# A change to a kernel

A Trainium2 kernel in raw Bass. Each change is traced through the code before it is run; then its result is given, and at the end why.

## The inputs

From the reference program:

~~~python
kernel_name = 'mk_flamingo_gated_d1_seqx_r4_47a221'
~~~

The reference program's inputs, by name, type and shape:

~~~text
x: float32 [8, 512, 256]
ctx_1024: float32 [8, 512, 256]
mask_Bx1x1xS2_ff0: float32 [8, 1, 1, 512]
g_xattn: float32 [1]
g_ffn: float32 [1]
L0_xattn_cq_w: float32 [256, 256]
L0_xattn_cq_b: float32 [256]
L0_xattn_ck_w: float32 [256, 256]
L0_xattn_ck_b: float32 [256]
L0_xattn_cv_w: float32 [256, 256]
L0_xattn_cv_b: float32 [256]
L0_xattn_co_w: float32 [256, 256]
L0_xattn_co_b: float32 [256]
L0_xattn_co_g: float32 [256]
L0_xattn_co_be: float32 [256]
L0_xattn_sq_w: float32 [256, 256]
L0_xattn_sq_b: float32 [256]
L0_xattn_sk_w: float32 [256, 256]
L0_xattn_sk_b: float32 [256]
L0_xattn_sv_w: float32 [256, 256]
L0_xattn_sv_b: float32 [256]
L0_xattn_so_w: float32 [256, 256]
L0_xattn_so_b: float32 [256]
L0_xattn_so_g: float32 [256]
L0_xattn_so_be: float32 [256]
L0_xattn_fi_w: float32 [256, 1024]
L0_xattn_fi_b: float32 [1024]
L0_xattn_fo_w: float32 [1024, 256]
L0_xattn_fo_b: float32 [256]
L0_xattn_fo_g: float32 [256]
L0_xattn_fo_be: float32 [256]
L0_ffn_rms_weight: float32 [256]
L0_ffn_gate_w: float32 [8, 256]
L0_ffn_w1: float32 [8, 896, 256]
L0_ffn_w2: float32 [8, 256, 896]
L0_ffn_w3: float32 [8, 896, 256]
~~~

## The kernel

This version passes the check below. Parts that the changes do not touch are left out, as marked.

~~~python
import concourse.bass as bass
from concourse import mybir
from contextlib import ExitStack
F32 = mybir.dt.float32
F32R = mybir.dt.float32r
BF16 = mybir.dt.bfloat16
U32 = mybir.dt.uint32
I32 = mybir.dt.int32
ALU = mybir.AluOpType
ACT = mybir.ActivationFunctionType
AX = mybir.AxisListType
P = 128
B, S, D = 8, 512, 256
H, DH = 16, 16
F = 1024
I = 896
NE = 8
QT = S // P
KD = D // P
KF = F // P
NP_ = H // 2
G = 4
# ... lines 23 to 28 left out
GT = 2
GR = GT * P
T = B * S
# ... lines 32 to 41 left out
MASK_ROW, MAX_ROW = 3 * DH, 3 * DH + 2
MAX_ROWS, SCORE_ROWS = MASK_ROW + 2, MAX_ROW + 2
STACKED = ((0, 1, 0), (0, 0, 1))
PERIOD_ITEMS = {0: [">k0"], 2: [">q0"], 4: ["<at3"], 6: ["<tb1"], 8: [">k1"], 10: ["<o0"],
                12: ["<o1"], 14: [">q1"], 16: ["at0"], 18: [">v0"], 20: [">v1"], 22: ["at1"],
                24: [">>in0"], 26: ["tb0"], 28: [">>in1"], 30: ["at2"]}
X_MOMENTS = {7: 0, 8: 1, 9: 2, 10: 3, 11: 4}
SUM_MOMENTS = {13: 0, 15: 1, 16: 2, 18: 3, 19: 4}
START_ITEMS = ["in0", "in1", "k0", "q0", "k1", "q1", "v0", "v1", ">in0", ">in1"]
START_MAXIMA = {"v1": range(0, 16), ">in1": range(16, LEAD)}
END_ITEMS = ["at3", "tb1", "o0", "o1"]
STAGED = ("in", "k", "q", "tb")
POOL_ITEMS = [">k0", ">q0", "<tb1", "max2", ">k1", ">>norm", "max3", ">q1", "<finish", ">max0",
              ">>ctx0", ">>ctx1", ">>in0", "tb0", ">>in1", ">>resid", ">max1"]
# ... lines 56 to 61 stand in the diff
def kind_of(name):
    name = name.strip("<>")
    return name[:-1] if name[-1].isdigit() else name
def present(name, before, after, after2):
    if name.startswith("<"):
        return bool(before)
    if name.startswith(">>"):
        if not after2:
            return False
        return after2[0] or kind_of(name) not in ("ctx", "norm")
    if name.startswith(">"):
        return bool(after)
    return True
def in_turn(slots, places):
# ... lines 76 to 96 left out
def split_products(hi_l, lo_l, hi_r, lo_r):
    return [(hi_l, hi_r), (hi_l, lo_r), (lo_l, hi_r)]
def attention_phase(nc, ctx, A, scratch):
    sb = lambda name, shape, dt=F32: ctx.enter_context(nc.sbuf_tensor(name, shape, dt))
    sem = lambda name: ctx.enter_context(nc.semaphore(name))
    ident = A["ident"]
    w_hi = sb("w_hi", [P, 8, KD, D], F32R)
    w_lo = sb("w_lo", [P, 8, KD, D], F32R)
    rows = {n: sb("row_" + n, [P, D]) for n in ATTN_ROWS}
    cols = sb("cols", [P, 6 * KD])
    col_of = lambda l, what, mt: cols[:, 6 * l + 2 * what + mt:6 * l + 2 * what + mt + 1]
    K, V, O = 1, 2, 3
    neg_half = sb("neg_half", [P, QT])
    kst = sb("kst", [P, 2, NP_, S], F32R)
    qst = sb("qst", [P, 2, NP_, S], F32R)
# ... lines 112 to 114 left out
    with nc.sbuf_tensor("w_raw", [P, 8, KD, D], F32) as w_raw, \
            nc.sbuf_tensor("v_bias", [P, 2 * KD, P], F32) as v_bias, \
            nc.sbuf_tensor("mask_raw", [B + 1, S], F32) as mask_raw, \
            nc.sbuf_tensor("mask_hi", [B + 1, S], F32R) as mask_hi, \
            nc.sbuf_tensor("mask_lo", [B + 1, S], F32R) as mask_lo, \
            nc.psum_tensor("folded", [P, 2, D], F32) as folded, \
# ... lines 121 to 142 left out
        def _(dve):
# ... lines 144 to 155 left out
            dve.scalar_tensor_tensor(mask_lo[:, :], mask_raw[:, :], 1 / SCALE,
                                     mask_hi[:, :].bitcast(F32), ALU.mult, ALU.subtract) \
# ... lines 158 to 165 left out
            for j in range(0, 8, 2):
                dve.wait_ge(hi_made, j + 1)
                dve.tensor_tensor(w_lo[:, j], w_raw[:, j], w_hi[:, j].bitcast(F32), ALU.subtract)
# ... lines 169 to 173 left out
        def _(pe):
            pe.wait_ge(spread, 2 * KD)
            for l in range(2):
                for k in range(KD):
                    ins = pe.matmul(folded[:, l], v_bias[:, KD * l + k], w_raw[:, 4 * l + O, k],
                                    start=k == 0, stop=k == KD - 1)
            ins.then_inc(fold_mm, 1)
        @block.gpsimd
        def _(pool):
# ... lines 183 to 186 left out
            for j in range(1, 8, 2):
                pool.wait_ge(hi_made, j + 1)
                pool.tensor_tensor(w_lo[:, j], w_raw[:, j], w_hi[:, j].bitcast(F32), ALU.subtract)
    parts = sb("parts", [P, 2, 2, S], F32R)
    staged = sb("staged", [P, STAGES, S])
    probs = A["spare"]
    a_hi = sb("a_hi", [P, KD, S], F32R)
    a_lo = sb("a_lo", [P, KD, S], F32R)
    ctx_hi = sb("ctx_hi", [P, KD, S], F32R)
    ctx_lo = sb("ctx_lo", [P, KD, S], F32R)
    c_hi = sb("c_hi", [P, KD, S], F32R)
    c_lo = sb("c_lo", [P, KD, S], F32R)
    x_tok = sb("x_tok", [P, KEPT, QT, D])
    ctx_t = sb("ctx_t", [P, KD, S])
    at_tok = sb("at_tok", [P, QT, P])
    sum_tok = sb("sum_tok", [P, QT, D])
    ev = sb("ev", [P, S])
# ... lines 204 to 210 left out
    ps = ctx.enter_context(nc.psum_tensor("ps", [P, 8, S], F32))
    SCORE, MAXIMA, OUT, MISC = 0, SCORE_BANKS, SCORE_BANKS + MAX_BANKS, SCORE_BANKS + MAX_BANKS + 1
# ... lines 213 to 230 left out
    o_mm, sum_made = sem("o_mm"), sem("sum_made")
# ... lines 232 to 265 left out
    with nc.Block() as block:
        @block.sync
        def _(sp):
            def load_x(u, cross, b):
                if u:
                    sp.wait_ge(x_in, 16 * u)
                if u >= KEPT:
                    sp.wait_ge(sum_made, 2 * (u - KEPT + 1))
# ... lines 274 to 281 left out
            def load_mask(u, par, cross, b):
# ... lines 283 to 289 left out
                for half in range(2):
                    row = BLOCK * half + MASK_ROW
                    sp.dma_start(kst[row:row + 2, par, :, :].bitcast(F32),
                                 src.to_broadcast([2, NP_, S])).then_inc(mask_in, 16)
# ... lines 294 to 384 left out
        def _(pool):
            def spread_row(name):
                return rows[name][:, :].unsqueeze(1).to_broadcast([P, QT, D])
# ... lines 388 to 392 left out
            def split(hi, lo, source, up, ups, hi_made, lo_made, count):
# ... lines 394 to 396 left out
                pool.tensor_tensor(lo, source, hi.bitcast(F32), ALU.subtract) \
                    .then_inc(lo_made, 1)
            def item(name, stage, u, cross, b):
# ... lines 400 to 429 left out
                elif kind == "norm":
                    root(0, x_var, x_root, b + 1)
                    for qt in range(QT):
                        x = x_tok[:, u % KEPT, qt]
                        pool.tensor_scalar(x, x, mv[:, 0, qt, 0:1], rstd[:, 0, qt:qt + 1],
                                           ALU.subtract, ALU.mult).then_inc(x_normed, 1)
# ... lines 436 to 440 left out
                elif kind == "finish":
                    root(1, t_var, t_root, u + 1)
                    for qt in range(QT):
                        pool.tensor_scalar(sum_tok[:, qt], sum_tok[:, qt], mv[:, 1, qt, 0:1],
                                           rstd[:, 1, qt:qt + 1], ALU.subtract, ALU.mult) \
# ... lines 446 to 483 left out
        def _(act):
            held = {}
            def up(ready, done, count, bank, stage, name, u, b, bias=None):
# ... lines 487 to 490 left out
                if bias is None:
                    act.activation(staged[:, stage], ps[:, bank], ACT.Copy).then_inc(done, 1)
                else:
                    act.activation(staged[:, stage], ps[:, bank], ACT.Identity, bias=bias) \
                        .then_inc(done, 1)
            def item(name, bank, stage, u, cross, b, par):
# ... lines 497 to 506 left out
                elif kind == "v":
                    act.wait_ge(v_mm, u * 2 + n + 1)
                    act.activation(vaug[:, par, 2 * n:2 * n + 2, :, 0:DH],
                                   ps[:, bank].rearrange("p (t h d) -> p t h d", t=2, d=DH),
                                   ACT.Copy).then_inc(v_made, 1)
# ... lines 512 to 518 left out
            def outputs(u, g):
                act.wait_ge(pv_mm, u * (NG * QT) + QT * g + QT)
                act.activation(ev[:, :], ps[:, OUT], ACT.Copy).then_inc(ev_made, 1)
# ... lines 522 to 526 left out
            def period(u, par, now, before, after, after2):
# ... lines 528 to 531 left out
                for s in range(SLOTS):
                    if s % 8 == 2 and (s > 8 or before):
                        outputs(u if s > 8 else u - 1, (s // 8 - 1) % NG)
                    for half in range(2):
# ... lines 536 to 539 left out
                        act.activation(probs[:, e % 8], ps[:, score_bank(e, par)], ACT.Exp,
# ... lines 541 to 554 left out
        def _(dve):
            def item(name, bank, u, cross, b, par):
                kind, n = kind_of(name), int(name[-1])
                bank += MISC
                if kind == "at":
                    dve.wait_ge(at_tr, u * NG + n + 1)
                    src = ps[:, bank].rearrange("p (q j d) -> p q j d", q=QT, j=G)
# ... lines 562 to 570 left out
                elif kind == "o":
# ... lines 572 to 576 left out
                    dve.tensor_tensor(sum_tok[:, 2 * n:2 * n + 2],
                                      ps[:, bank].rearrange("p (t d) -> p t d", t=2),
                                      x_tok[:, u % KEPT, 2 * n:2 * n + 2], ALU.add) \
                        .then_inc(sum_made, 1)
# ... lines 581 to 601 left out
            def sum_moments(step, u):
                if step == 0:
                    dve.wait_ge(sum_made, u * 2 + 2)
                    if u:
                        dve.wait_ge(t_aggr, u * QT)
                if step < QT:
                    spread(1, sum_tok, t_stats, step)
                else:
                    if u:
                        dve.wait_ge(t_normed, u * QT)
                    gather(1, t_stats, t_aggr, t_var, u)
            def reduce_max(u, m, par):
# ... lines 614 to 618 left out
                dve.tensor_reduce(nz[:, g % 2, place:place + 1], ps[:, max_bank(m, par)], AX.X,
# ... lines 620 to 636 left out
            def end(u, now):
# ... lines 638 to 640 left out
                for step in range(QT + 1):
                    sum_moments(step, u)
            def period(u, par, now, before, after, after2):
                banks = period_banks(before, after, after2)
                late = []
                for s in range(SLOTS):
# ... lines 647 to 655 left out
                    if before and s in SUM_MOMENTS:
                        sum_moments(SUM_MOMENTS[s], u - 1)
# ... lines 658 to 661 left out
        def _(pe):
            taken = {n: [] for n in range(MISC_BANKS)}
            def frees(name, u, b):
                kind, n = kind_of(name), int(name[-1])
                return {"in": lambda: (in_up, u * KD + n + 1),
# ... lines 667 to 671 left out
                        "o": lambda: (sum_made, u * 2 + n + 1)}[kind]()
            def turn(bank, src, mt):
                for qt in range(QT):
                    ins = pe.transpose(ps[:, bank, qt * P:(qt + 1) * P],
                                       src[:, qt, mt * P:(mt + 1) * P], ident[:, :])
                return ins
            def product(out, left, right):
                terms = [t for ls, rs in zip(left, right) for t in split_products(*ls, *rs)]
                for n, (l_, r_) in enumerate(terms):
                    ins = pe.matmul(out, l_, r_, start=n == 0, stop=n == len(terms) - 1)
                return ins
            def item(name, place, u, cross, b):
# ... lines 684 to 697 left out
                elif kind in ("k", "q"):
# ... lines 699 to 705 left out
                    product(ps[:, bank], [w("qk".index(kind), k, c) for k in range(KD)],
                            [(side[0][:, k], side[1][:, k]) for k in range(KD)]).then_inc(qk_mm, 1)
                elif kind == "v":
                    for t in range(2):
                        c = slice((2 * n + t) * P, (2 * n + t + 1) * P)
                        ins = product(ps[:, bank, t * D:(t + 1) * D],
                                      [(key_side[0][:, k, c], key_side[1][:, k, c]) for k in range(KD)],
                                      [w(V, k, slice(0, D)) for k in range(KD)])
                    ins.then_inc(v_mm, 1)
                elif kind == "at":
                    pe.wait_ge(ev_made, u * NG + n + 1)
                    for qt in range(QT):
                        ins = pe.transpose(ps[:, bank, qt * P:(qt + 1) * P],
                                           ev[:, qt * P:(qt + 1) * P], ident[:, :])
                    ins.then_inc(at_tr, 1)
# ... lines 721 to 723 left out
                elif kind == "o":
                    if n == 0:
                        pe.wait_ge(c_lo_made, u * KD + KD)
                    for t in range(2):
                        c = slice((2 * n + t) * P, (2 * n + t + 1) * P)
                        ins = product(ps[:, bank, t * D:(t + 1) * D],
                                      [(c_hi[:, k, c], c_lo[:, k, c]) for k in range(KD)],
                                      [w(O, k, slice(0, D)) for k in range(KD)])
                    ins.then_inc(o_mm, 1)
            def maximum(u, m, par):
# ... lines 734 to 745 left out
                pe.matmul(ps[:, max_bank(m, par)], queries[:, qt], kst[block, par, pair, :],
                          start=True, stop=True).then_inc(max_mm, 1)
            def score(u, e, par):
# ... lines 749 to 754 left out
                pe.matmul(ps[:, score_bank(e, par)], kst[block, par, pair, kt * P:(kt + 1) * P],
                          qst[block, par, pair, :], start=True, stop=True).then_inc(score_mm, 1)
            def values(u, g, kt, par):
# ... lines 758 to 763 left out
                for j in range(G):
                    ins = pe.matmul(ps[32 * j:32 * j + 32, OUT], vaug[:, par, kt, G * g + j],
                                    probs[:, (4 * kt + j) % 8], start=kt == 0, stop=kt == QT - 1,
                                    tile_position=(0, 32 * j))
                ins.then_inc(pv_mm, 1)
# ... lines 769 to 805 left out
def gelu_phase(nc, ctx, A, scratch):
    sb = lambda name, shape, dt=F32: ctx.enter_context(nc.sbuf_tensor(name, shape, dt))
    sem = lambda name: ctx.enter_context(nc.semaphore(name))
# ... lines 809 to 812 left out
    fo_hi = sb("fo_hi", [P, KF, D], F32R)
    fo_lo = sb("fo_lo", [P, KF, D], F32R)
    gate_hi = sb("gate_hi", [P, KD, NE], F32R)
    gate_lo = sb("gate_lo", [P, KD, NE], F32R)
    rows = {n: sb("row_" + n, [P, D]) for n in GELU_ROWS}
    fi_b = sb("fi_b", [P, KF])
    neg_half = sb("neg_half2", [P, 2 * QT])
    before = sb("before", [P, P], BF16)
    ones_sq = sb("ones_sq", [P, P], BF16)
    gate_raw = sb("gate_raw", [P, KD, NE])
    g_raw = sb("g_raw", [P, 2])
    fi_col = lambda mt: fi_b[:, mt:mt + 1]
    fi_raw, fo_raw = A["fi_raw"], A["fo_raw"]
    x2_tok = sb("x2_tok", [P, 3, QT, D])
    x_tok = sb("gx_tok", [P, 2, QT, D])
    s_tok = sb("s_tok", [P, QT, D])
    hn_tok = sb("hn_tok", [P, 2, QT, DX])
    a_hi = sb("g_hi", [P, 2, KD, S], F32R)
    a_lo = sb("g_lo", [P, 2, KD, S], F32R)
# ... lines 832 to 839 stand in the diff
    s_rstd = sb("s_rstd", [P, QT])
    y_var = sb("y_var", [P, 2, QT])
    y_rstd = sb("y_rstd", [P, 2, QT])
    coef = sb("coef", [P, 3, QT])
    settled = sb("g_settled", [P, 1])
    logits = sb("logits", [P, QT, NE])
    max8 = sb("max8", [P, QT, 8])
    idx8 = sb("idx8", [P, QT, 8], U32)
    onehot = sb("onehot", [P, 2, QT, NE])
    weighed = sb("weighed", [P, 2, QT, NE])
    place = sb("place", [P, QT, NE])
    chosen_f = sb("chosen_f", [P, QT, 2])
    slot_f = sb("slot_f", [P, 2 * QT])
    picks = sb("picks", [P, QT, NE], BF16)
    slot_now = sb("slot_now", [P, 2, 2 * QT], U32)
# ... lines 855 to 860 stand in the diff
        sem(n) for n in ("rows_in", "fi_hi_made", "fi_lo_made", "fo_hi_made", "fo_lo_made"))
    gate_hi_made, gate_lo_made, zeroed, ones_made, iota_made, tanh_made, scaled = (
        sem(n) for n in ("gate_hi_made", "gate_lo_made", "zeroed", "ones_made", "iota_made",
                         "tanh_made", "scaled"))
    x2_in = [sem(f"x2_in{k}") for k in range(3)]
    x_in = [sem("gx_in0"), sem("gx_in1")]
    tr_in, a_hi_made, a_lo_made = sem("g_tr_in"), sem("a_hi_made"), sem("a_lo_made")
    res_made, base_made = sem("g_res_made"), sem("base_made")
    fi_mm, gelu_made, in_hi_made, fo_mm, fo_done = (
        sem(n) for n in ("fi_mm", "gelu_made", "gin_hi_made", "fo_mm", "fo_done"))
    lo_pool, lo_dve = sem("lo_pool"), sem("lo_dve")
    sum_made = sem("g_sum_made")
    s_stats, s_aggr, s_var_made, s_root, gained, y_made = (
        sem(n) for n in ("s_stats", "s_aggr", "s_var_made", "s_root", "gained", "y_made"))
# ... lines 875 to 891 left out
    with nc.Block() as block:
        @block.sync
        def _(sp):
            def load_x2(b):
                if b >= 3:
                    sp.wait_ge(sum_made, (b - 2) * QT)
                sp.dma_start(x2_tok[:, b % 3], scratch["x2"][b]).then_inc(x2_in[b % 3], 16)
# ... lines 899 to 902 left out
            def store(b):
                sp.wait_ge(out_made, (b + 1) * QT)
                sp.dma_start(scratch["out"][b * S:(b + 1) * S, :].rearrange("(p q) d -> p q d", q=QT),
# ... lines 906 to 926 left out
        def _(pool):
            def row(name):
                return rows[name][:, :].unsqueeze(1).to_broadcast([P, QT, D])
            def residual(b):
                pool.wait_ge(x2_in[b % 3], loads(b, 3))
                pool.wait_ge(tr_in, b * KD + KD)
                pool.tensor_tensor(x2_tok[:, b % 3], x2_tok[:, b % 3], row("fo_b"), ALU.add) \
# ... lines 934 to 938 left out
            def s_root_of(b):
                pool.wait_ge(s_var_made, b + 1)
                pool.tensor_tensor(s_rstd[:, :], s_var[:, :], neg_half[:, 0:QT], ALU.pow) \
                    .then_inc(s_root, 1)
# ... lines 943 to 947 left out
            def scatter(b):
# ... lines 949 to 951 left out
                pool.iota(hn_tok[:, k, :, ROW], pattern=[[1, QT]], base=b * S, channel_multiplier=QT,
# ... lines 953 to 969 left out
            pool.tensor_scalar(first_row[:, :], experts[:, :], float(CAP), 0.0, ALU.mult, ALU.add) \
                .then_inc(iota_made, 1)
            pool.wait_ge(fo_hi_made, 1)
            pool.tensor_tensor(fo_lo[:, :, :], fo_raw[:, :, :], fo_hi[:, :, :].bitcast(F32),
                               ALU.subtract).then_inc(fo_lo_made, 1)
            pool.wait_ge(rows_in, 16 * n_rows)
            pool.wait_ge(tanh_made, 1)
            for n in ("fo_g", "fo_be"):
                pool.tensor_scalar(rows[n][:, :], rows[n][:, :], tanh_g[:, 0:1], 0.0, ALU.mult,
                                   ALU.add).then_inc(scaled, 1)
            pool.wait_ge(scaled, 2)
            def period(i, gelu, first, second, following):
                for s in range(KF):
                    if gelu and s == 1:
# ... lines 984 to 997 stand in the diff
            run(pool, period)
            for k in range(2):
                pool.wait_ge(scattered[k], scatters(B - 2 + k))
        @block.scalar
        def _(act):
            def high(dst, bank, done, ready, count, **scale):
                act.wait_ge(ready, count)
                act.activation(dst, ps[:, bank], ACT.Copy, **scale).then_inc(done, 1)
            def high_in(b, mt):
                high(a_hi[:, b % 2, mt], in_bank(b, mt), a_hi_made, tr_in, b * KD + mt + 1)
            def high_hn(b, mt):
                high(hn_hi[:, mt], BANK[f"hn{mt}"], hn_hi_made, tr_hn, b * KD + mt + 1,
                     scale=rms_col[:, mt:mt + 1])
            def output(b):
# ... lines 1012 to 1018 left out
            act.activation(fi_hi[:, :, :], fi_raw[:, :, :], ACT.Copy).then_inc(fi_hi_made, 1)
            high_in(0, 0)
            high_in(0, 1)
            act.wait_ge(rows_in, 16 * n_rows)
            act.activation(tanh_g[:, :], g_raw[:, :], ACT.Tanh).then_inc(tanh_made, 1)
            act.wait_ge(tanh_made, 1)
            act.activation(half_g[:, :], tanh_g[:, 1:2], ACT.Copy, scale=0.5)
            act.activation(gate_hi[:, :, :], gate_raw[:, :, :], ACT.Copy).then_inc(gate_hi_made, 1)
            def period(i, gelu, first, second, following):
                for s in range(KF):
                    if gelu:
                        act.wait_ge(fi_mm, i * KF + s + 1)
                        n, m = i * KF + s - 4, (s - 4) % KF
                        if n >= 0:
                            done = n // KF
                            if m in POOL_LO:
                                act.wait_ge(lo_pool, done * len(POOL_LO) + POOL_LO.index(m) + 1)
                            else:
                                act.wait_ge(lo_dve, done * len(DVE_LO) + DVE_LO.index(m) + 1)
# ... lines 1038 to 1057 stand in the diff
            def low_in(b, mt):
                dve.wait_ge(a_hi_made, b * KD + mt + 1)
                dve.tensor_tensor(a_lo[:, b % 2, mt], ps[:, in_bank(b, mt)],
                                  a_hi[:, b % 2, mt].bitcast(F32), ALU.subtract).then_inc(a_lo_made, 1)
            def low_hn(b, mt):
                dve.wait_ge(hn_hi_made, b * KD + mt + 1)
                dve.scalar_tensor_tensor(hn_lo[:, mt], ps[:, BANK[f"hn{mt}"]],
                                         rms_col[:, mt:mt + 1], hn_hi[:, mt].bitcast(F32),
# ... lines 1066 to 1080 stand in the diff
                    dve.wait_ge(made, b * QT + qt + 1)
                    dve.bn_stats(stats[:, n, qt], src[:, qt]).then_inc(in_stats, 1)
                dve.wait_ge(in_stats, (b + 1) * QT)
                dve.tensor_copy(settled[:, :], stats[:, n, 0, 0:1])
                for qt in range(QT):
                    dve.bn_aggr(mv[:, n, qt], stats[:, n, qt]).then_inc(in_aggr, 1)
                dve.wait_ge(in_aggr, (b + 1) * QT)
            def layer_moments(b):
                moments(0, s_tok, sum_made, s_stats, s_aggr, b)
                dve.tensor_scalar(s_var[:, :], mv[:, 0, :, 1], LN_EPS, None, ALU.add) \
                    .then_inc(s_var_made, 1)
                dve.wait_ge(scaled, 2)
                for qt in range(QT):
                    dve.scalar_tensor_tensor(s_tok[:, qt], s_tok[:, qt], mv[:, 0, qt, 0:1],
                                             rows["fo_g"][:, :], ALU.subtract, ALU.mult) \
                        .then_inc(gained, 1)
            def gated_sum(b):
                dve.wait_ge(s_root, b + 1)
                dve.wait_ge(base_made, b + 1)
                for qt in range(QT):
                    dve.wait_ge(gained, b * QT + qt + 1)
                    dve.scalar_tensor_tensor(x_tok[:, b % 2, qt], s_tok[:, qt], s_rstd[:, qt:qt + 1],
                                             x_tok[:, b % 2, qt], ALU.mult, ALU.add) \
                        .then_inc(y_made, 1)
            def sum_moments(b):
                moments(1, x_tok[:, b % 2], y_made, y_stats, y_aggr, b)
                dve.tensor_scalar(y_var[:, 0], mv[:, 1, :, 1], LN_EPS, None, ALU.add) \
                    .then_inc(y_var_made, 1)
                dve.tensor_scalar(y_var[:, 1], mv[:, 1, :, 1], 1.0 + RMS_EPS, RMS_EPS * LN_EPS,
                                  ALU.mult, ALU.add).then_inc(y_var_made, 1)
            def hidden(b):
                k = b % 2
                dve.wait_ge(y_root, b + 1)
                if b >= 2:
                    dve.wait_ge(scattered[b % 2], scatters(b - 2))
                for qt in range(QT):
                    dve.tensor_scalar(hn_tok[:, k, qt, 0:D], x_tok[:, k, qt], mv[:, 1, qt, 0:1],
                                      y_rstd[:, 1, qt:qt + 1], ALU.subtract, ALU.mult) \
                        .then_inc(hn_made, 1)
                if b:
                    dve.wait_ge(out_made, b * QT)
                dve.tensor_scalar(coef[:, 0], y_rstd[:, 0], tanh_g[:, 1:2], None, ALU.mult) \
                    .then_inc(coef_step, 1)
                dve.wait_ge(coef_step, 3 * b + 1)
                dve.scalar_tensor_tensor(coef[:, 1], coef[:, 0], -1.0, mv[:, 1, :, 0], ALU.mult,
                                         ALU.mult).then_inc(coef_step, 1)
                dve.tensor_scalar(coef[:, 2], coef[:, 0], 1.0, None, ALU.add).then_inc(coef_step, 1)
            def route_to_picks(b):
                k, n = b % 2, [0]
                def link(ins):
                    n[0] += 1
                    ins.then_inc(route, 1)
                def settle():
                    dve.wait_ge(route, b * ROUTE_STEPS + n[0])
                dve.wait_ge(lg_mm, b + 1)
                link(dve.tensor_copy(logits[:, :, :], ps[:, BANK["lg"], 0:QT * NE]
                                     .rearrange("p (q e) -> p q e", q=QT)))
                settle()
                dve.tensor_copy(settled[:, :], logits[:, 0, 0:1])
                for qt in range(QT):
                    link(dve.max(max8[:, qt], logits[:, qt]))
                settle()
                dve.tensor_copy(settled[:, :], max8[:, 0, 0:1])
                for qt in range(QT):
                    link(dve.max_index(idx8[:, qt], max8[:, qt], logits[:, qt]))
                settle()
                if b >= 2:
                    dve.wait_ge(scattered[b % 2], scatters(b - 2))
                link(dve.tensor_tensor(hn_tok[:, k, :, GAP], max8[:, :, 0], max8[:, :, 1],
                                       ALU.subtract))
                link(dve.tensor_copy(chosen_f[:, :, :], idx8[:, :, 0:2]))
                link(dve.tensor_copy(hn_tok[:, k, :, FIRST], idx8[:, :, 0]))
                link(dve.tensor_copy(running[:, 0], running[:, QT]))
                settle()
                for s in range(2):
                    link(dve.tensor_tensor(
                        onehot[:, s], experts[:, :].unsqueeze(1).to_broadcast([P, QT, NE]),
                        chosen_f[:, :, s].unsqueeze(2).to_broadcast([P, QT, NE]), ALU.is_equal))
                settle()
                dve.tensor_tensor(picks[:, :, :], onehot[:, 0], onehot[:, 1], ALU.add) \
                    .then_inc(picks_made, 1)
                return n[0]
            def route_to_slots(b, begun):
                n = [begun]
                def link(ins):
                    n[0] += 1
                    ins.then_inc(route, 1)
                    dve.wait_ge(route, b * ROUTE_STEPS + n[0])
                dve.wait_ge(rank_mm, b + 1)
                ranks = ps[:, BANK["rank"]]
                for qt in range(QT):
                    link(dve.tensor_tensor(running[:, qt + 1], ranks[:, (QT + qt) * NE:(QT + qt + 1) * NE],
                                           running[:, qt], ALU.add))
                link(dve.tensor_tensor(place[:, :, :],
                                       ranks[:, 0:QT * NE].rearrange("p (q e) -> p q e", q=QT),
                                       running[:, 0:QT], ALU.add))
                link(dve.tensor_tensor(place[:, :, :], place[:, :, :],
                                       first_row[:, :].unsqueeze(1).to_broadcast([P, QT, NE]),
                                       ALU.add))
                for s in range(2):
                    link(dve.tensor_tensor(weighed[:, s], onehot[:, s], place[:, :, :], ALU.mult))
                link(dve.tensor_reduce(slot_f[:, :], weighed[:, :, :, :].rearrange("p s q e -> p (s q) e"),
                                       AX.X, ALU.add))
                if b >= 2:
                    dve.wait_ge(scattered[b % 2], scatters(b - 2))
                dve.tensor_copy(slot_now[:, b % 2], slot_f[:, :]).then_inc(slots_made, 1)
                assert n[0] == ROUTE_STEPS, n[0]
            dve.memset(running[:, :, :], 0.0).then_inc(zeroed, 1)
            dve.wait_ge(A["gelu_weights_in"], 32)
            dve.tensor_copy(fo_hi[:, :, :], fo_raw[:, :, :]).then_inc(fo_hi_made, 1)
            dve.wait_ge(fi_hi_made, 1)
            dve.tensor_tensor(fi_lo[:, :, :], fi_raw[:, :, :], fi_hi[:, :, :].bitcast(F32),
                              ALU.subtract).then_inc(fi_lo_made, 1)
            low_in(0, 0)
            low_in(0, 1)
            dve.wait_ge(gate_hi_made, 1)
            dve.tensor_tensor(gate_lo[:, :, :], gate_raw[:, :, :], gate_hi[:, :, :].bitcast(F32),
                              ALU.subtract).then_inc(gate_lo_made, 1)
            dve.wait_ge(iota_made, 2)
            dve.wait_ge(zeroed, 1)
# ... lines 1201 to 1232 stand in the diff
            def turn(bank, src, mt):
                for qt in range(QT):
                    ins = pe.transpose(ps[:, bank, qt * P:(qt + 1) * P],
                                       src[:, qt, mt * P:(mt + 1) * P], ident[:, :])
                return ins
            def product(out, left, right):
                terms = [t for ls, rs in zip(left, right) for t in split_products(*ls, *rs)]
                for n, (l_, r_) in enumerate(terms):
                    ins = pe.matmul(out, l_, r_, start=n == 0, stop=n == len(terms) - 1)
                return ins
            def turn_in(b, mt):
                if mt == 0:
                    pe.wait_ge(x2_in[b % 3], loads(b, 3))
                if b:
                    pe.wait_ge(a_lo_made, b * KD + mt)
                turn(in_bank(b, mt), x2_tok[:, b % 3], mt).then_inc(tr_in, 1)
            def turn_hn(b, mt):
                if mt == 0:
                    pe.wait_ge(hn_made, b * QT + QT)
                    if b:
                        pe.wait_ge(slots_made, b)
                turn(BANK[f"hn{mt}"], hn_tok[:, b % 2, :, 0:D], mt).then_inc(tr_hn, 1)
            def second_product(b, mt):
                if b == 0 and mt == 0:
                    pe.wait_ge(fo_lo_made, 1)
                if mt in POOL_LO:
                    pe.wait_ge(lo_pool, b * len(POOL_LO) + POOL_LO.index(mt) + 1)
# ... lines 1260 to 1272 stand in the diff
                if mt < KF - 1:
                    ins.then_inc(fo_mm, 1)
            for mt in range(KD):
                turn_in(0, mt)
            def period(i, gelu, first, second, following):
                for s in range(KF):
                    if gelu:
                        if s == 0:
                            pe.wait_ge(a_lo_made, i * KD + KD)
                            if i == 0:
                                pe.wait_ge(fi_lo_made, 1)
                        if i * KF + s >= 2:
                            pe.wait_ge(gelu_made, i * KF + s - 1)
                        c = slice(s * P, (s + 1) * P)
# ... lines 1287 to 1300 stand in the diff
                        pe.wait_ge(hn_lo_made, b * KD + KD)
                        for qt in range(QT):
                            c = slice(qt * P, (qt + 1) * P)
                            ins = product(ps[:, BANK["lg"], qt * NE:(qt + 1) * NE],
# ... lines 1305 to 1311 stand in the diff
                            pe.wait_ge(ones_made, 4)
                        pe.wait_ge(picks_made, i - 1)
                        flat = picks[:, :, :].rearrange("p q e -> p (q e)")
                        pe.matmul(ps[:, BANK["rank"], 0:QT * NE], before[:, :], flat, start=True,
# ... lines 1316 to 1322 stand in the diff
    sb = lambda name, shape, dt=F32: ctx.enter_context(nc.sbuf_tensor(name, shape, dt))
    sem = lambda name: ctx.enter_context(nc.semaphore(name))
    ident, experts, running = A["ident"], A["experts"], A["running"]
    table = sb("table", [P, 2, STEPS], I32)
    half_g, rms_col = A["half_g"], A["rms_col"]
    expert_of = sb("expert_of", [P, STEPS])
    w_raw = sb("we_raw", [P, 3, KD * I])
    raw_in = [sem(f"raw_in{c}") for c in range(3)]
    counts_i = sb("counts_i", [P, NE], I32)
    zeros = sb("zeros", [P, GT, DX])
    ps = ctx.enter_context(nc.psum_tensor("ps_e", [P, 8, 512], F32))
    with nc.sbuf_tensor("steps_f", [P, STEPS], F32) as steps_f, \
            nc.sbuf_tensor("firsts", [P, NE], F32) as firsts, \
            nc.sbuf_tensor("need", [P, NE], F32) as need, \
# ... lines 1337 to 1339 left out
            nc.sbuf_tensor("found", [P, 6, STEPS], F32) as found, \
# ... lines 1341 to 1351 left out
        def _(dve):
            n = [0]
            def step(ins):
                n[0] += 1
                ins.then_inc(chain_sem, 1)
# ... lines 1357 to 1378 left out
            expert, begun, spare, inside, row = (found[:, m] for m in range(5))
# ... lines 1380 to 1384 left out
            step(dve.tensor_reduce(begun, by_step, AX.X, ALU.add))
            step(dve.tensor_tensor(inside, steps_f[:, :], begun, ALU.subtract))
# ... lines 1387 to 1393 left out
        def _(sp):
# ... lines 1395 to 1401 left out
            sp.dma_start(scratch["out"][T:T + GR, :].rearrange("(t p) d -> p t d", p=P),
                         zeros[:, :, 0:D]).then_inc(padded, 16)
            sp.wait_ge(table_made, 1)
            first = sp.value_load(table[0:1, 0, 0:1], min_val=0, max_val=NE - 1)
            for c in range(3):
                sp.dma_start(w_raw[:, c], A["experts_w"][bass.ds(first, 1), c]
# ... lines 1408 to 1422 left out
    eo = sb("eo_sb", [P, 2, GT, D])
# ... lines 1424 to 1439 left out
    OUT_BANK, X_BANK = UPS, 7
# ... lines 1441 to 1443 left out
    with nc.Block() as block:
# ... lines 1445 to 1465 left out
        def _(dve):
            def lo_of_w(n, k, c):
                dve.wait_ge(whi_made, n * 3 + c + 1)
                dve.tensor_tensor(w_lo[:, k, c], w_raw[:, c], w_hi[:, k, c].bitcast(F32),
                                  ALU.subtract).then_inc(wlo_made, 1)
            def lo_of_x(n, k, mt):
                dve.wait_ge(xhi_made, n * 2 + 2)
                dve.scalar_tensor_tensor(x_lo[:, k, mt], ps[:, X_BANK, mt * GR:(mt + 1) * GR], rms_col[:, mt:mt + 1],
                                         x_hi[:, k, mt].bitcast(F32), ALU.mult, ALU.subtract) \
                    .then_inc(xlo_made, 1)
            def side(i, n, k):
# ... lines 1477 to 1483 left out
                dve.scalar_tensor_tensor(sided[:, 1], sided[:, 0], 2.0, x_raw[:, k, :, GAP],
                                         ALU.mult, ALU.subtract).then_inc(share_side, 1)
# ... lines 1486 to 1495 left out
            def body(i, k, last):
                n = i * 2 + k
                for it in range(KI):
# ... lines 1499 to 1503 left out
                    dve.tensor_tensor(u_f[:, q % UPS], ps[:, q % UPS, GR:2 * GR], silu[:, q % UPS],
# ... lines 1505 to 1518 left out
        def _(pool):
# ... lines 1520 to 1534 left out
            def body(i, k, last):
                n = i * 2 + k
                for it in range(KI):
                    q = n * KI + it
                    pool.wait_ge(uhi_made, q + 1)
                    pool.tensor_tensor(u_lo[:, it], u_f[:, q % UPS], u_hi[:, it].bitcast(F32),
                                       ALU.subtract).then_inc(ulo_made, 1)
# ... lines 1542 to 1553 left out
        def _(act):
            def hi_of_w(n, k, c):
# ... lines 1556 to 1560 left out
                act.activation(w_hi[:, k, c], w_raw[:, c], ACT.Copy).then_inc(whi_made, 1)
            def hi_of_x(n, k, mt):
                act.wait_ge(xt_mm, n * 2 + 2)
                act.activation(x_hi[:, k, mt], ps[:, X_BANK, mt * GR:(mt + 1) * GR], ACT.Copy, scale=rms_col[:, mt:mt + 1]) \
                    .then_inc(xhi_made, 1)
            def hi_of_u(n, k, it):
# ... lines 1567 to 1569 left out
                act.activation(u_hi[:, it], u_f[:, (n * KI + it) % UPS], ACT.Copy) \
# ... lines 1571 to 1577 left out
            def put_out(n, k):
# ... lines 1579 to 1582 left out
                for t in range(GT):
                    act.activation(eo[:, k, t], ps[:, OUT_BANK + GT * k + t, 0:D], ACT.Copy,
# ... lines 1585 to 1589 left out
            def body(i, k, last):
                n = i * 2 + k
                for it in range(KI):
# ... lines 1593 to 1596 left out
                    act.activation(silu[:, q % UPS], ps[:, q % UPS, 0:GR], ACT.Silu) \
# ... lines 1598 to 1612 left out
        def _(pe):
            def turn_rows(i, n, k, mt):
# ... lines 1615 to 1618 left out
                for t in range(GT):
                    ins = pe.transpose(ps[:, X_BANK, mt * GR + t * P:mt * GR + (t + 1) * P],
                                       x_raw[:, k, t, mt * P:(mt + 1) * P], ident[:, :])
                ins.then_inc(xt_mm, 1)
            def up(n, k, it):
# ... lines 1624 to 1626 left out
                for c in range(2):
# ... lines 1628 to 1630 left out
                    terms = [t for kt in range(KD)
                             for t in split_products(cut(w_hi, kt), cut(w_lo, kt),
                                                     x_hi[:, k, kt], x_lo[:, k, kt])]
                    for m, (left, right) in enumerate(terms):
                        ins = pe.matmul(ps[:, q % UPS, c * GR:(c + 1) * GR], left, right, start=m == 0,
                                        stop=m == len(terms) - 1)
                    ins.then_inc(up_mm, 1)
            def down(n, k, it):
# ... lines 1639 to 1643 left out
                w2 = slice(it * D, (it + 1) * D)
                for t in range(GT):
                    rows = slice(t * P, (t + 1) * P)
                    terms = split_products(u_hi[:, it, rows], u_lo[:, it, rows],
                                           w_hi[:, k, 2, w2], w_lo[:, k, 2, w2])
                    for m, (left, right) in enumerate(terms):
                        ins = pe.matmul(ps[:, OUT_BANK + GT * k + t, 0:D], left, right, start=it == 0 and m == 0,
                                        stop=it == KI - 1 and m == len(terms) - 1)
                ins.then_inc(down_kt, 1)
# ... lines 1653 to 1667 left out
def build(nc, A, out):
    with ExitStack() as ctx:
        sb = lambda name, shape, dt=F32: ctx.enter_context(nc.sbuf_tensor(name, shape, dt))
        A["ident"] = sb("ident", [P, P])
        A["spare"] = sb("spare", [P, 8, S])
        A["fi_raw"] = A["spare"][:, 0:4].rearrange("p (k a) n -> p k (a n)", k=KD)
        A["fo_raw"] = A["spare"][:, 4:8].rearrange("p k (a n) -> p (k a) n", n=D)
# ... lines 1675 to 1682 left out
        x2 = nc.dram_tensor("x2", [B, P, QT, D], F32).ap()
        x1 = nc.dram_tensor("x1", [B, P, QT, D], F32).ap()
        parts = nc.dram_tensor("parts_kept", [2, KD, 2, P, S], F32).ap()
        maxima = nc.dram_tensor("maxima", [2, 2, P, QT * 32], F32).ap()
        masks = nc.dram_tensor("masks", [2, B + 1, S], F32).ap()
# ... lines 1688 to 1703 left out
def kernel(**inputs):
# ... lines 1705 to 1717 left out
    tokens = lambda a: np.asarray(a).reshape(B, QT, P, D).transpose(0, 2, 1, 3)
    give("x", tokens(inputs["x"]))
    give("ctx", np.asarray(inputs["ctx_1024"]).transpose(0, 2, 1).reshape(B, KD, P, S)
         .transpose(0, 2, 1, 3))
    give("mask", np.asarray(inputs["mask_Bx1x1xS2_ff0"]).reshape(B, S))
# ... lines 1723 to 1734 left out
    give("fi_b", X["fi_b"].reshape(KF, P).T)
# ... lines 1736 to 1739 left out
    out = nc.dram_tensor("out", [T + GR, D], F32, kind="ExternalOutput").ap()
    build(nc, A, out)
    r = run_bass_kernel_spmd(nc, [arrays], core_ids=[0])
    return r.results[0]["out"][:T].reshape(B, P, QT, D).transpose(0, 2, 1, 3).reshape(B, S, D)
~~~

## The check

Each version is built for the chip and then run in the instruction-level simulator with its race detector on. The run must end, and the outputs must be finite and agree with the reference within bounds. A version can fail by a data race, a semaphore race, a deadlock, NaN or inf, wrong values, a read of memory that it has not written, or a refusal by the build. The simulator fills memory that was never written with NaN and refuses most reads of bytes that still belong to an earlier tile. The race detector takes semaphore waits and drains, with what follows from them, as order. Queue order serves between TensorE's matmuls and transposes, except in the row-tile case below; on another engine it does not order a compute instruction's write after an earlier compute instruction's read, whatever the distance. It also counts as data races, when nothing orders them, two engines on one PSUM bank and 32-partition quadrant, reads included; two matmuls from different row tiles of one tiling mode into one bank and quadrant; and two Pool instructions in which different Q7 cores both read or both write the same 16 partitions, the cores being counted from each operand's start partition. A wait on an engine's compute instruction covers its earlier compute instructions. Most reads of SBUF or PSUM bytes last written under another tensor's name are refused, padding included.

## Change 1, to the kernel above

~~~diff
--- before.py
+++ after.py
@@ -56,6 +56,7 @@
 STAGES, KEPT = 3, 4
 POOL_LO, DVE_LO = (3, 4), (0, 1, 2, 5, 6, 7)
 ROUTE_STEPS = 24
+FO_LAG = 4
 UPS, LAG = 3, 4
 DX = D + 3
 GAP, FIRST, ROW = D, D + 1, D + 2
@@ -832,8 +833,8 @@
     hn_hi = sb("hn_hi", [P, KD, S], F32R)
     hn_lo = sb("hn_lo", [P, KD, S], F32R)
     gelu_out = sb("gelu_out", [P, 4, S])
-    in_hi = sb("gelu_hi", [P, 4, S], F32R)
-    in_lo = sb("gelu_lo", [P, 4, S], F32R)
+    in_hi = sb("gelu_hi", [P, KF, S], F32R)
+    in_lo = sb("gelu_lo", [P, KF, S], F32R)
     stats = sb("g_stats", [P, 2, QT, 6])
     mv = sb("g_mv", [P, 2, QT, 2])
     s_var = sb("s_var", [P, QT])
@@ -855,6 +856,8 @@
     ps = ctx.enter_context(nc.psum_tensor("ps_g", [P, 8, S], F32))
     FI, FO = 0, 2
     BANK = {"hn0": 6, "hn1": 7, "lg": 6, "rank": 6}
+    def fo_half(b, qt):
+        return ps[:, FO + qt, b % 2 * D:(b % 2 + 1) * D]
     def in_bank(b, mt):
         return 6 if b == 0 and mt else 7
     rows_in, fi_hi_made, fi_lo_made, fo_hi_made, fo_lo_made = (
@@ -984,14 +987,14 @@
                         residual(i)
                     if first and s == 2:
                         base(i - 1)
-                    if first and s == 3:
-                        s_root_of(i - 1)
                     if gelu and s in POOL_LO:
                         pool.wait_ge(in_hi_made, i * KF + s + 1)
-                        pool.tensor_tensor(in_lo[:, s % 4], gelu_out[:, s % 4],
-                                           in_hi[:, s % 4].bitcast(F32), ALU.subtract) \
+                        pool.tensor_tensor(in_lo[:, s], gelu_out[:, s % 4],
+                                           in_hi[:, s].bitcast(F32), ALU.subtract) \
                             .then_inc(lo_pool, 1)
-                    if first and s == 6:
+                    if first and s == 5:
+                        s_root_of(i - 1)
+                    if first and s == 7:
                         y_root_of(i - 1)
                     if second and s == 7:
                         scatter(i - 2)
@@ -1038,20 +1041,20 @@
                         act.activation(gelu_out[:, s % 4], ps[:, FI + s % 2], ACT.Gelu, bias=fi_col(s)) \
                             .then_inc(gelu_made, 1)
                         act.wait_ge(gelu_made, i * KF + s + 1)
-                        if n >= 0:
-                            if m == KF - 1:
-                                act.wait_ge(fo_done, QT * (n // KF + 1))
+                        if i:
+                            if s == KF - 1:
+                                act.wait_ge(fo_done, QT * i)
                             else:
-                                act.wait_ge(fo_mm, (KF - 1) * (n // KF) + m + 1)
-                        act.activation(in_hi[:, s % 4], gelu_out[:, s % 4], ACT.Copy) \
+                                act.wait_ge(fo_mm, (KF - 1) * (i - 1) + s + 1)
+                        act.activation(in_hi[:, s], gelu_out[:, s % 4], ACT.Copy) \
                             .then_inc(in_hi_made, 1)
                     if s == 1 and second:
                         for mt in range(KD):
                             high_hn(i - 2, mt)
                     if s == 2 and second:
                         output(i - 2)
-                    if s in (4, 6) and following:
-                        high_in(i + 1, (s - 4) // 2)
+                    if s in (3, 5) and following:
+                        high_in(i + 1, (s - 3) // 2)
             run(act, period)
         @block.vector
         def _(dve):
@@ -1066,15 +1069,15 @@
                                          ALU.mult, ALU.subtract).then_inc(hn_lo_made, 1)
             def low_slice(i, s):
                 dve.wait_ge(in_hi_made, i * KF + s + 1)
-                dve.tensor_tensor(in_lo[:, s % 4], gelu_out[:, s % 4],
-                                  in_hi[:, s % 4].bitcast(F32), ALU.subtract).then_inc(lo_dve, 1)
+                dve.tensor_tensor(in_lo[:, s], gelu_out[:, s % 4],
+                                  in_hi[:, s].bitcast(F32), ALU.subtract).then_inc(lo_dve, 1)
             def layer_sum(b):
                 dve.wait_ge(res_made, b + 1)
                 if b:
                     dve.wait_ge(y_made, b * QT)
                 for qt in range(QT):
                     dve.wait_ge(fo_done, b * QT + qt + 1)
-                    dve.tensor_tensor(s_tok[:, qt], ps[:, FO + qt, 0:D], x2_tok[:, b % 3, qt],
+                    dve.tensor_tensor(s_tok[:, qt], fo_half(b, qt), x2_tok[:, b % 3, qt],
                                       ALU.add).then_inc(sum_made, 1)
             def moments(n, src, made, in_stats, in_aggr, b):
                 for qt in range(QT):
@@ -1201,32 +1204,29 @@
             begun = [0]
             def period(i, gelu, first, second, following):
                 for s in range(KF):
-                    if s == 2:
-                        if second:
-                            for mt in range(KD):
-                                low_hn(i - 2, mt)
+                    if gelu and s in DVE_LO:
+                        low_slice(i, s)
+                    if s == 1 and second:
+                        for mt in range(KD):
+                            low_hn(i - 2, mt)
+                    if s == 3:
                         if first:
                             layer_sum(i - 1)
-                    if s == 3 and first:
-                        layer_moments(i - 1)
-                    if s == 4:
-                        if second:
-                            begun[0] = route_to_picks(i - 2)
-                        if first:
-                            gated_sum(i - 1)
+                            layer_moments(i - 1)
                         if following:
                             low_in(i + 1, 0)
-                    if s == 5 and first:
-                        sum_moments(i - 1)
-                    if s == 6:
-                        if second:
-                            route_to_slots(i - 2, begun[0])
+                    if s == 4 and second:
+                        begun[0] = route_to_picks(i - 2)
+                    if s == 5:
                         if following:
                             low_in(i + 1, 1)
                         if first:
-                            hidden(i - 1)
-                    if gelu and s in DVE_LO:
-                        low_slice(i, s)
+                            gated_sum(i - 1)
+                            sum_moments(i - 1)
+                    if s == 6 and second:
+                        route_to_slots(i - 2, begun[0])
+                    if s == 7 and first:
+                        hidden(i - 1)
             run(dve, period)
         @block.tensor
         def _(pe):
@@ -1260,13 +1260,13 @@
                 else:
                     pe.wait_ge(lo_dve, b * len(DVE_LO) + DVE_LO.index(mt) + 1)
                 for qt in range(QT):
-                    if mt == 0 and b:
-                        pe.wait_ge(sum_made, (b - 1) * QT + qt + 1)
+                    if mt == 0 and b >= 2:
+                        pe.wait_ge(sum_made, (b - 2) * QT + qt + 1)
                     c = slice(qt * P, (qt + 1) * P)
-                    terms = split_products(in_hi[:, mt % 4, c], in_lo[:, mt % 4, c], fo_hi[:, mt],
+                    terms = split_products(in_hi[:, mt, c], in_lo[:, mt, c], fo_hi[:, mt],
                                            fo_lo[:, mt])
                     for n, (left, right) in enumerate(terms):
-                        ins = pe.matmul(ps[:, FO + qt, 0:D], left, right, start=mt == 0 and n == 0,
+                        ins = pe.matmul(fo_half(b, qt), left, right, start=mt == 0 and n == 0,
                                         stop=mt == KF - 1 and n == len(terms) - 1)
                     if mt == KF - 1:
                         ins.then_inc(fo_done, 1)
@@ -1287,14 +1287,14 @@
                         product(ps[:, FI + s % 2], [(fi_hi[:, m, c], fi_lo[:, m, c]) for m in range(KD)],
                                 [(a_hi[:, i % 2, m], a_lo[:, i % 2, m]) for m in range(KD)]) \
                             .then_inc(fi_mm, 1)
-                    if s < 3 and first:
-                        second_product(i - 1, KF - 3 + s)
-                    if s >= 3 and gelu:
-                        second_product(i, s - 3)
+                    if s < FO_LAG and first:
+                        second_product(i - 1, KF - FO_LAG + s)
+                    if s >= FO_LAG and gelu:
+                        second_product(i, s - FO_LAG)
                     if s == 1 and second:
                         for mt in range(KD):
                             turn_hn(i - 2, mt)
-                    if s == 3 and second:
+                    if s == 2 and second:
                         b = i - 2
                         if b == 0:
                             pe.wait_ge(gate_lo_made, 1)
@@ -1305,7 +1305,7 @@
                                           [(hn_hi[:, m, c], hn_lo[:, m, c]) for m in range(KD)],
                                           [(gate_hi[:, m], gate_lo[:, m]) for m in range(KD)])
                         ins.then_inc(lg_mm, 1)
-                    if s == 4 and following:
+                    if s == 3 and following:
                         turn_in(i + 1, 0)
                     if s == 5 and second:
                         if i == 2:
@@ -1316,7 +1316,7 @@
                                   stop=True)
                         pe.matmul(ps[:, BANK["rank"], QT * NE:2 * QT * NE], ones_sq[:, :], flat,
                                   start=True, stop=True).then_inc(rank_mm, 1)
-                    if s == 6 and following:
+                    if s == 5 and following:
                         turn_in(i + 1, 1)
             run(pe, period)
 def expert_phase(nc, ctx, A, scratch):
~~~

### Trace

1. The hunks in order.
- `FO_LAG = 4` is new.
- `in_hi`, `in_lo` grow from 4 to KF = 8 slots.
- `fo_half(b, qt)` names columns 0:256 or 256:512 of PSUM bank `FO + qt` (banks 2 to 5), by parity of b.
- Pool: `in_lo[:, s]`; `s_root_of` moves to s = 5, `y_root_of` to s = 7.
- ScalarE: waits on `fo_done`/`fo_mm` recounted for 8 slots; `high_in` moves to s = 3, 5.
- VectorE: `low_slice` slots; `layer_sum` reads `fo_half`.
- VectorE period reordered: `low_slice` first, `low_hn` s = 1, `layer_sum` and `layer_moments` s = 3, `gated_sum` s = 5, `hidden` s = 7.
- TensorE `second_product`: wait on `sum_made` now for b − 2; writes `fo_half`.
- TensorE period: lag 4; logits at s = 2; `turn_in` at s = 3, 5.

2. SBUF. Each of the two tensors grows by 4 × 512 × 4 = 8192 bytes, 16 KiB per partition together. Printed large tensors of this phase, in KiB: `spare` 16, `fo_hi/lo` 16, `x2_tok` 12, `x_tok` 8, `s_tok` 4, `hn_tok` about 8, `a_hi/lo` 16, `hn_hi/lo` 8, `gelu_out` 8, `in_hi/lo` 32; `fi_hi/lo`, by the shape of `fi_raw`, 16. That is about 144 KiB of about 208. Lines 809 to 812 and part of `build` are left out, so the total is not complete; the printed part leaves about 60 KiB.

3. Slots of `in_hi`. ScalarE writes `in_hi[:, s]` for batch i after `fo_mm >= 7(i − 1) + s + 1`, or `fo_done >= 4i` for s = 7. `fo_mm` rises once per mt < 7, so i = 1, s = 0 needs 1 (product (0, 0)); i = 3, s = 6 needs 21 (product (2, 6)). These are the last readers of the slot. `in_lo[:, s]` is written after `in_hi_made >= 8i + s + 1`, which follows that wait. The reuse of `gelu_out[:, s % 4]` keeps its `lo_pool`/`lo_dve` waits at n = 8i + s − 4. Closed.

4. Progress through one period i, TensorE order: s0 `fi`, product (i − 1, 4); s1 `fi`, (i − 1, 5), `turn_hn`; s2 `fi`, (i − 1, 6), logits; s3 `fi`, (i − 1, 7), `turn_in(i + 1, 0)`; s4 `fi`, (i, 0); s5 `fi`, (i, 1), rank, `turn_in(i + 1, 1)`.
- Logits wait on `hn_lo_made`. VectorE `low_hn` at s1 needs `hn_hi_made`, from ScalarE s1, which needs `tr_hn` from TensorE s1. No cycle.
- VectorE `layer_sum(i − 1)` at s3 needs `fo_done`, raised at TensorE s3; that product needs `lo_dve` of slice 7 of the previous period, already issued.
- `turn_in(i + 1, 0)` feeds ScalarE `high_in` at s3 and VectorE `low_in` at s3.
- Product (i, 0) needs `low_slice(i, 0)`, VectorE s0. Product (i, 1) needs s1.
- Rank needs `picks_made` from VectorE s4, behind `layer_moments`, which needs nothing later from TensorE.
- VectorE s5: `low_slice(i, 5)`, `low_in(i + 1, 1)` (TensorE s5, ScalarE s5), `gated_sum` waits `s_root`; Pool reaches s5 after its slices 3, 4, and `s_var_made` came at VectorE s3.
- `hidden` at s7 waits `y_root`; Pool s7 needs the variances from VectorE s5 (the body of `y_root_of` is left out).
No cycle appears in the printed waits.

5. Bank 6 and 7. `turn_hn` writes them after `hn_made >= 4b + 4`, raised at VectorE s7 of the previous period, after `low_in` (s5) and `route_to_slots` (s6). Logits overwrite bank 6 after `hn_lo_made`. `turn_in(i + 1, 0)` writes bank 7 after that same wait in TensorE order, when `second` holds, and waits `a_lo_made >= 2b + mt`. Rank follows `picks_made`, after the logits copy. Ordered.

6. Banks 2 to 5: does the new half close the conflict? `ps` is `[P, 8, 512]` fp32, so `ps[:, FO + qt]` is one 2 KiB bank, and both halves of `fo_half` lie in it, on all 128 partitions. Reader: `dve.tensor_tensor(s_tok[:, qt], fo_half(b, qt), ...)`, then `sum_made`. Writer: `pe.matmul(fo_half(b, qt), ...)`.
Period 0: products (0, 0..3) at s = 4..7 write columns 0:256. Period 1: (0, 4..7) at s = 0..3; `fo_done` reaches 1..4 at s3. VectorE at s3 runs `layer_sum(0)`, reading columns 0:256 of banks 2, 3, 4, 5; `sum_made` goes 1..4.
TensorE at s4 runs `second_product(1, 0)`, writing columns 256:512 of bank 2 first. The old line `if mt == 0 and b:` waited `sum_made >= qt + 1`. The new line `if mt == 0 and b >= 2:` gives no wait for b = 1.

7. Does another wait order these matmuls behind `layer_sum(0)`? TensorE waits between product (0, 7) and product (1, 0):
- `turn_in(2, 0)`: `x2_in[2]` and `a_lo_made >= 4`. `load_x2(2)` has no wait (`b >= 3`). `a_lo_made` = 4 comes from `low_in(1, 1)` in period 0.
- `fi` at s4: `gelu_made >= 8 + 4 − 1 = 11`, Gelu of s = 2 in period 1. Before it ScalarE waited for n = 6: `lo_dve` of slice 6 of batch 0, and `fo_mm` counts.
- `lo_dve >= 1·6 + 0 + 1 = 7`: `low_slice(1, 0)`, VectorE s0, which precedes `layer_sum(0)` at s3.
None of these follows the reads at VectorE s3. In the other direction, `layer_sum(0)` waits only `res_made >= 1` and `fo_done >= qt + 1`, which cover matmuls up to batch 0. So the TensorE writes to bank 2, columns 256:512, and the VectorE read of bank 2, columns 0:256, are unordered. The Trainium skill, "PSUM — Partial Sum Buffer", states that two engines on one bank and quadrant collide even at disjoint columns, and that the guard must go by bank, not by address. The check counts that pair as a data race.

8. Middle and last trips. For b = 2 the wait is `sum_made >= qt + 1`, which covers `layer_sum(0)`, the reader of the same half; `layer_sum(1)` (values 5..8) reads the other half of the same bank in the same period, uncovered. For b = 7 the wait is 21..24, while `layer_sum(6)` raises 25..28. In periods i ≥ 2 the extra wait `hn_lo_made` comes from VectorE s1, also before s3. The conflict repeats for every b from 1 to 7.

9. Accumulation bits. `start=True` at (b, 0) clears the bits of the whole bank, but group b − 1 finished at s3 and group b starts at s4; matmuls complete in program order by the Trainium skill, "TensorE: Matmul & The Clock Gate". Data of the other half is kept. Values are unaffected.

10. `x2_tok`, `s_tok`. `load_x2(b)` still waits `sum_made >= 4(b − 2)`, and `layer_sum` still waits `y_made >= 4b`; both counts are unchanged by the move.

11. Weighing. Space, slot counts and progress close on the printed lines. The one fault is the missing order between `second_product(1, 0)` and `layer_sum(0)` on banks 2 to 5. No chain of waits links them on any schedule, and it is first met in period 1 of `gelu_phase`. The forecast is a data race of the PSUM bank kind.

Verdict before the run: it fails with a data race (chance of passing: 4 in 100).

### Result

The version failed with a data race.

~~~text
PsumBankConflict: PSUM bank conflict (core 0): PE WRITE(ps_g) and the earlier DVE READ(ps_g) both use PSUM bank 2, partitions 0-31, and nothing orders them: the earlier instruction is DVE instruction #1533 and engine PE is only synchronized with DVE instructions through #1530.
Prior Instruction I-18241 : DVE TensorTensor wait:S[fo_done]>=1 out=[dt.float32@s_tok_set:[[1024, 128], [1, 256]]] in=[dt.float32@ps_g_set+1024:[[4096, 128], [1, 256]], dt.float32@x2_tok_set:[[3072, 128], [1, 256]]] op=AluOpType.add  update:S[g_sum_made]++1
Current Instruction I-19511 :  PE Matmult wait:S[lo_dve]>=7 out=[dt.float32@ps_g_set+1280:[[4096, 128], [1, 256]]] in=[dt.float32r@fo_hi_set:[[2048, 128], [1, 256]], dt.float32r@gelu_hi_set:[[4096, 128], [1, 128]]] start_tensor_calc=True stop_tensor_calc=False tile_size=(128, 128) tile_position=(0, 0) 
~~~

## Trying a fix

Step 6 found it: `DVE instruction #1533` is the `layer_sum(0)` read of bank 2, columns 0:256; I-19511 is `second_product(1, 0)` writing columns 256:512. Its printed `lo_dve >= 7` reaches DVE only through #1530. The repair must wait for batch b − 1 on each bank.

~~~diff
--- before.py
+++ after.py
@@ -1261,6 +1261,6 @@
                     pe.wait_ge(lo_dve, b * len(DVE_LO) + DVE_LO.index(mt) + 1)
                 for qt in range(QT):
-                    if mt == 0 and b >= 2:
-                        pe.wait_ge(sum_made, (b - 2) * QT + qt + 1)
+                    if mt == 0 and b:
+                        pe.wait_ge(sum_made, (b - 1) * QT + qt + 1)
                     c = slice(qt * P, (qt + 1) * P)
                     terms = split_products(in_hi[:, mt, c], in_lo[:, mt, c], fo_hi[:, mt],
~~~

Each first write to bank `FO + qt` now follows the read that raises `sum_made` to 4(b − 1) + qt + 1; later products follow in TensorE order. The new wait at TensorE s4 needs `layer_sum` at VectorE s3, which needs `fo_done` from TensorE s3 and slices 0 to 3, so no cycle appears. Space is unchanged. What remains is a second fault in the reordered periods, resting on left-out bodies, that the first race hid. Chance of passing: 88 in 100.

The patched version passed the check.

The pass confirms the order of the banks and the progress in the simulator, not on a chip. The patch cures the fault and gives up, bank by bank, the overlap of `second_product(b, 0)` with `layer_sum(b - 1)`; the matmuls on bank `FO + qt` may still run while `layer_sum` reads a later bank. The halves of `fo_half` stay but no longer relax any wait. In the forecast, "slices 0 to 3" is false: slice 3 is in `POOL_LO`, so VectorE runs only `low_slice` 0, 1 and 2 before `layer_sum`. The forecast's second fault, guessed from left-out bodies, did not appear.

## Why change 1 failed

The rule is in the message and in the Trainium skill, "PSUM — Partial Sum Buffer": two engines on one bank and quadrant collide even at disjoint columns. On a chip an overlap would raise `PSUM_COLLISION` and can give the reader wrong data (not run). Before the change, `pe.wait_ge(sum_made, (b - 1) * QT + qt + 1)` under `if mt == 0 and b:` protected these banks.

The trace in hindsight. Steps 6 and 7 decided it, and both findings hold. One quote in step 7 is too narrow: "`fo_done >= qt + 1`, which cover matmuls up to batch 0". In queue order that wait also covers the `fi` products of batch 1 for s = 0 to 3, though not product (1, 0), so the finding stands. Steps 2 and 4 rested partly on left-out lines (allocations, `y_root_of`). The build and the run of the patched version, which keeps the 8 slots and the reordering, settle space and progress in the simulator.

To carry over. When a change double-buffers a matmul output inside PSUM and relaxes the wait on the reader, compute the bank of each half: while two halves of one 2 KiB bank share a 32-partition quadrant, a TensorE write to one half and another engine's read of the other must still be ordered against each other.
